# A change to a kernel

A Trainium2 kernel in raw Bass. Each change is traced through the code before it is run; then its result is given, and at the end why.

## The inputs

From the reference program:

~~~python
kernel_name = 'mk_sandwich_d1_jaxref_r4_e4b3e1'
~~~

The reference program's inputs, by name, type and shape:

~~~text
L0_attn_x: float32 [8, 512, 256]
L0_attn_W_qkv: float32 [768, 256]
L0_attn_W_o: float32 [256, 256]
L0_attn_W_LTM: float32 [16, 16, 16]
L0_attn_V_gs: float32 [16]
L0_attn_V_T0: float32 [16]
L0_attn_beta_tau: float32 [16]
L0_attn_beta_gm: float32 [16]
L0_attn_C_ch: float32 [16]
L0_attn_gamma: float32 [16]
L0_attn_alpha_ppd: float32 [1]
L0_attn_IC_threshold: float32 [1]
L0_ffn_W_fc: float32 [1024, 256]
L0_ffn_W_proj: float32 [256, 1024]
~~~

## The kernel

This version passes the check below. Parts that the changes do not touch are left out, as marked.

~~~python
from contextlib import ExitStack
import numpy as np
import concourse.bass as bass
from concourse import mybir
F32 = mybir.dt.float32
F32R = mybir.dt.float32r
BF16 = mybir.dt.bfloat16
ALU = mybir.AluOpType
ACT = mybir.ActivationFunctionType
AX = mybir.AxisListType
B, L, D, H, DK, F = 8, 512, 256, 16, 16, 1024
P = 128
# ... lines 13 to 19 left out
HS = SLOTS // HALVES
# ... lines 21 to 25 left out
STEPS, BETA, THRESHOLD = 5, 0.9, 1.0
def spike_count(y):
    mem, spikes = np.float32(0), 0
    for _ in range(STEPS):
# ... lines 30 to 33 left out
def spike_drives():
    out = []
    for k in range(1, STEPS + 1):
# ... lines 37 to 44 left out
def step_features(s):
    j = s % HS
    first = j // 2 + 8 * (j % 2)
    return s // HS, (first, first + 4)
def build(nc, x, w_qkv, w_o, w_fc, w_proj, w_ltm, head_params, shared_params, ident, head_mask, pick, out):
    ctx = ExitStack()
    with ctx:
# ... lines 52 to 90 left out
        passed = sb("passed", [P, TILES, D])
        total = {n: sb(f"total{n}", [P, TILES]) for n in (1, 4)}
        minus_mean = {4: sb("minus_mean4", [P, TILES])}
        minus_mean_x = [sb(f"minus_mean_x{i}", [P, TILES]) for i in range(3)]
        minus_half = sb("minus_half", [P, TILES])
        xa = sb("xa", [P, TILES, D])
        xf = sb("xf", [P, KT, L])
        xt = sb("xt", [P, 2, KT, L], F32R)
        kc = sb("kc", [P, L])
        ksq = sb("ksq", [P, L])
        kdev = sb("kdev", [P, TILES * HH])
        krd = sb("krd", [P, TILES * HH])
        krx = sb("krx", [P, TILES, DK, HH])
        kf = sb("kf", [P, L])
        qf = sb("qf", [P, HALVES, L])
        vf = sb("vf", [P, HALVES, L])
        vrep = sb("vrep", [P, NV, L])
        v_rows = nc.dram_tensor("v_rows", (2 * HALVES, P, L), F32, kind="Internal").ap()
        state = sb("state", [P, NS, 2, L])
        prod = sb("prod", [P, NZ, 2, L])
        yt = sb("yt", [P, HALVES, L])
        oo = sb("oo", [P, TILES, D])
        x1 = [sb(f"x1_{i}", [P, TILES, D]) for i in range(2)]
        x1f = sb("x1f", [P, KT, L])
        x1t = sb("x1t", [P, 2, KT, L], F32R)
        hr = sb("hr", [P, 2, L])
        ht = sb("ht", [P, FT, L])
        yf = sb("yf", [P, TILES, D])
        spk = sb("spk", [P, TILES, D])
        sign = sb("sign", [P, 2, STEPS, 2, D], BF16)
        drive_sb = sb("drive_sb", [P, STEPS])
        ident_b = sb("ident_b", [P, P], BF16)
        wfc_raw = ht[:, :, :].rearrange("p f l -> p (f l)")[:, 0:KT * F].rearrange("p (t n) -> p t n", t=KT)
        wqkv_raw = state[:, :, :, :].rearrange("p z i l -> p (z i l)")[:, 0:KT * 3 * D].rearrange(
            "p (t n) -> p t n", t=KT)
        p_u = [ps(f"p_u{i}", [P, L]) for i in range(NU)]
        p_k = ps("p_k", [P, L])
        p_y = ps("p_y", [P, L])
        p_a = ps("p_a", [P, L])
        p_c = [ps(f"p_c{i}", [P, L]) for i in range(2)]
        S = {name: sem(name) for name in """
            x_in wv_in wkq_in params_in tables_in weights_in again_in out_done
            setup_ready setup_exp wv_high wv_low wk_high wk_low wq_high wq_low wide_high wide_low
            halves_set ones_ready wv_mean wv_centred wkq_mean wkq_centred wide_mean wide_copied wide_centred wo_mean wo_centred tables_done setup_step
            n1_stats n1_sum n1_mean n1_var n1_dev n1_step n1_done  xt_turned xt_done xt_high xt_low
            k_proj k_sq k_var k_dev k_rdev k_spread k_scale k_done k_bank  v_proj v_done  q_proj q_done
            v_out hebb_done state_done prod_done sum_done y_done
            o_proj o_done n2_var n2_dev n2_step n2_done x1_done
            n3_var n3_dev n3_step n3_done  x1_turned x1t_done x1t_high x1t_low
            up_done relu_done h_done down_done yf_done
            sign_done count_done spk_done n4_stats n4_mean n4_var n4_dev n4_step n4_offset n4_done pool_step res_done
            tail_out tail_x1 tail_var2 tail_dev2 tail_var3 tail_dev3 tail_n3 tail_turned tail_high tail_low tail_up tail_relu tail_h
            tail_down tail_prod tail_var4 tail_dev4 tail_offset tail_norm4 tail_sum tail_res tail_step""".split()}
        v_in = [sem(f"v_in{i}") for i in range(NV)]
        def at(value):
            return max(value, 0) if isinstance(value, int) else value
        def run(iteration):
            iteration(0, True, False, False, True)
            iteration(1, True, True, False, True)
            iteration(2, True, True, True, True)
            for g in range(3, B - 1):
                iteration(g, True, True, True, True)
            iteration(B - 1, True, True, True, False)
        def tokens(u):
            return slice(u * P, (u + 1) * P)
        def heads_inside(a):
            return a.rearrange("(h e) n -> e h n", e=DK)
        def heads_first(w):
            return w.rearrange("p (c h e) -> p c h e", h=HH, e=DK)
        def heads_last(w):
            return w.rearrange("p (c e h) -> p c h e", h=HH, e=DK)
        def by_tile(a, b):
            return a[b * L:(b + 1) * L, :].rearrange("(u p) d -> p u d", p=P)
        LAST = B - 1
        def pair_cols(pair):
            return slice(2 * pair * P, 2 * (pair + 1) * P)
        def part(bank, i):
            return bank[:, i * D:(i + 1) * D]
        turn_bank = [p_a, p_y]
        TAIL_SET = {2: 1, 3: 2, 4: 1}
        up_bank = [p_u[2], p_k, p_u[0], p_u[1]]
        down_bank = [p_a, p_y, p_u[2], p_k]
        PASSES = ((0, 0), (0, 1), (1, 0))
        block = ctx.enter_context(nc.Block())
        @block.sync
        def _(sp):
            w_rows = w_qkv.rearrange("(t p) n -> p t n", p=P)
            sp.dma_start(xa[:, :, :], by_tile(x, 0)).then_inc(S["x_in"], 16)
            sp.dma_start(ident_sb[:, :], ident).then_inc(S["tables_in"], 16)
            sp.dma_start(wqkv_raw[:, :, 2 * D:3 * D], w_rows[:, :, 2 * D:3 * D]).then_inc(S["wv_in"], 16)
            sp.dma_start(wqkv_raw[:, :, 0:2 * D], w_rows[:, :, 0:2 * D]).then_inc(S["wkq_in"], 16)
            sp.dma_start(wfc_raw, w_fc.rearrange("(t p) n -> p t n", p=P)).then_inc(S["weights_in"], 16)
            sp.dma_start(wo_sb[:, :, :], w_o.rearrange("(t p) n -> p t n", p=P)).then_inc(S["weights_in"], 16)
            sp.dma_start(wproj_sb[:, :, :], w_proj.rearrange("(t p) n -> p t n", p=P)).then_inc(S["weights_in"], 16)
            def load_x(b):
                sp.wait_ge(S["xt_turned"], at(KT * b))
                sp.dma_start(xa[:, :, :], by_tile(x, b)).then_inc(S["x_in"], 16)
            def store_v(b, half):
                sp.wait_ge(S["v_done"], at(2 * b + half + 1))
                sp.dma_start(v_rows[(2 * b + half) % 4], vf[:, half, :]).then_inc(S["v_out"], 16)
            def spread_v(b, s):
                half, features = step_features(s)
                if s % HS == 0:
                    sp.wait_ge(S["v_out"], 16 * (2 * b + half + 1))
                for i, d in enumerate(features):
                    n = 2 * (SLOTS * b + s) + i
                    sp.wait_ge(S["hebb_done"], at(n - NV + 1))
                    rows = v_rows[(2 * b + half) % 4, d * HH:(d + 1) * HH, :]
                    sp.dma_start(vrep[:, n % NV, :], rows.unsqueeze(0).broadcast_to([DK, HH, L])).then_inc(
                        v_in[n % NV], 16)
            def store_out(b):
                sp.wait_ge(S["res_done"], at(b + 1))
                sp.dma_start(by_tile(out, b), x1[b % 2][:, :, :]).then_inc(S["out_done"], 16)
            def load_again(b):
                sp.wait_ge(S["out_done"], at(16 * (b - 1)))
                sp.dma_start(x1[b % 2][:, :, :], by_tile(x, b)).then_inc(S["again_in"], 16)
            load_x(1)
            store_v(0, 0)
            for g in range(B):
                for s in range(SLOTS):
                    spread_v(g, s)
                    if s == 4: store_v(g, 1)
                    if s == 2 and g >= 3: store_out(g - 3)
                    if s == 5 and g >= 1: load_again(g - 1)
                    if s == 6 and g == LAST:
                        sp.wait_ge(S["xt_turned"], KT * B)
                        sp.dma_start(xa[:, :, :], by_tile(x, LAST)).then_inc(S["again_in"], 16)
                    if s == 13 and g < B - 1: store_v(g + 1, 0)
                    if s == 12 and g < B - 2: load_x(g + 2)
            store_out(B - 3)
            store_out(B - 2)
            for u in range(TILES):
                if u < TILES - 1:
                    sp.wait_ge(S["tail_sum"], u + 1)
                else:
                    sp.wait_ge(S["tail_res"], 1)
                row = LAST * L + u * P
                sp.dma_start(out[row:row + P, :], xa[:, u, :]).then_inc(S["out_done"], 16)
            sp.wait_ge(S["out_done"], 16 * (LAST + TILES))
        @block.tensor
        def _(pe):
            def turn_x(b, t):
                pe.wait_ge(S["k_done"], at(2 * b))
                pe.wait_ge(S["xt_done"], at(KT * b + t))
                pe.wait_ge(S["n1_done"], at(TILES * (b + 1)))
                for u in range(TILES):
                    last = pe.transpose(p_a[:, tokens(u)], xa[:, u, t * P:(t + 1) * P], ident_sb[:, :])
                last.then_inc(S["xt_turned"], 1)
            def project(b, first_col, done, bank=p_a):
                for t in range(KT):
                    for i, j in PASSES:
                        last = pe.matmul(bank[:, :], wqkv_s[:, i, t, first_col:first_col + P], xt[:, j, t, :],
                                         start=(t == i == j == 0), stop=(t == KT - 1 and i == 1))
                last.then_inc(S[done], 1)
            def project_v(b, half):
                pe.wait_ge(S["xt_low"], at(KT * (b + 1)))
                pe.wait_ge(S["k_done"], at(2 * b + half))
                if half == 0: pe.wait_ge(S["x1t_done"], at(KT * (b - 1) - 1))
                project(b, 2 * D + half * P, "v_proj")
            def project_k(b, half):
                pe.wait_ge(S["v_done"], at(2 * b + half + 1))
                project(b, D + half * P, "k_proj")
            def project_q(b, half):
                pe.wait_ge(S["k_dev"], at(2 * b + half + 1))
                project(b, half * P, "q_proj")
            def key_variance(b, half):
                pe.wait_ge(S["k_sq"], at(2 * b + half + 1))
                for u in range(TILES):
# ... lines 259 to 268 left out
            def sums(b, m):
# ... lines 270 to 275 left out
                if b == LAST and m == HS - 1:
                    pe.wait_ge(S["prod_done"], SLOTS * B - 1)
# ... lines 278 to 302 left out
            def count_spikes(b, pair):
                pe.wait_ge(S["sign_done"], at(2 * b + pair + 1))
                pe.wait_ge(S["yf_done"], at(TILES * b + 3 + pair))
                if pair == 1: pe.wait_ge(S["x1t_done"], KT * (b + 2))
                for j in range(STEPS):
                    last = pe.matmul(p_c[(pair + 1) % 2][:, :], ident_b[:, :], sign[:, pair, j, :, :],
                                     start=(j == 0), stop=(j == STEPS - 1))
                last.then_inc(S["count_done"], 1)
            def turn_x1(b, t):
                pe.wait_ge(S["n3_done"], at(TILES * (b + 1)))
                pe.wait_ge(S["k_done"], min(2 * (b + 2), 2 * B))
                pe.wait_ge(S["xt_done"], min(KT * (b + 3), KT * B))
# ... lines 315 to 350 left out
            def count_last():
                pe.wait_ge(S["sign_done"], 2 * (LAST - 1))
                pe.wait_ge(S["x1t_high"], KT * LAST)
                for j in range(STEPS):
                    last = pe.matmul(p_a[:, :], ident_b[:, :], sign[:, 1, j, :, :], start=(j == 0),
                                     stop=(j == STEPS - 1))
# ... lines 357 to 362 left out
            pe.wait_ge(S["wv_in"], 16)
            column_means(p_u[0][:, 0:D], wqkv_raw[:, :, 2 * D:3 * D], "wv_mean")
            pe.wait_ge(S["wkq_in"], 16)
            column_means(p_u[1][:, 0:2 * D], wqkv_raw[:, :, 0:2 * D], "wkq_mean")
            pe.wait_ge(S["tables_in"], 32)
# ... lines 368 to 378 left out
            def iteration(g, now, before, two_before, after):
                b, b1, b2 = g + 1, g - 1, g - 2
                for s in range(SLOTS):
                    if g == 0 and s == 1:
                        pe.wait_ge(S["weights_in"], 48)
# ... lines 384 to 392 left out
                    if before and s in (0, 1): sums(b1, 6 + s)
                    if now and s >= 4 and s % 2 == 0: sums(g, (s - 4) // 2)
                    if now:
                        if s == 0: project_v(g, 1)
                        if s == 1: project_k(g, 1)
                        if s == 1 and two_before: up(b2, 7)
                        if s == 2: key_variance(g, 1)
                    if before and s == 2:
# ... lines 401 to 405 left out
                    if two_before and 3 <= s < 7: down(b2, s - 3, before)
# ... lines 407 to 411 left out
                    if two_before and s == 8: count_spikes(b2, 0)
                    if two_before and after and s == 10: count_spikes(b2, 1)
                    if before and s == 9:
                        turn_x1(b1, 0)
                        turn_x1(b1, 1)
                    if after and not before and s == 11: key_variance(b, 0)
                    if after and not before and s == 13: key_scale(b, 0)
                    if before and after:
# ... lines 420 to 439 left out
            def tail_out(pair):
                pe.wait_ge(S["y_done"], 2 * B)
# ... lines 442 to 482 left out
        def _(act):
            act.dma_start(wt[:, :], heads_inside(w_ltm)).then_inc(S["params_in"], 16)
            act.dma_start(hp[:, :, :].rearrange("p n t -> p (n t)"),
                          heads_inside(head_params.rearrange("p n t -> p (n t)"))).then_inc(S["params_in"], 16)
            act.dma_start(shp[:, :], shared_params).then_inc(S["params_in"], 16)
            act.dma_start(mask_sb[:, :], heads_inside(head_mask)).then_inc(S["tables_in"], 16)
            act.wait_ge(S["setup_ready"], 1)
            nc.scalar.activation(zt[:, :], absv[:, :], ACT.Exp, scale=-1.0).then_inc(S["setup_exp"], 1)
            def deviation(n, b):
                act.wait_ge(S[f"n{n}_var"], at(b + 1))
                eps = eps_sb[:, 0:1] if n < 4 else eps_sb[:, 2:3] if b == LAST - 1 else eps_sb[:, 1:2]
                nc.scalar.activation(dev[n - 1][:, :], squares[n][:, :], ACT.Sqrt, bias=eps, scale=1.0 / D).then_inc(
                    S[f"n{n}_dev"], 1)
            def total_x(b):
                act.wait_ge(S["x_in"], 16 * (b + 1))
                for u in range(TILES):
                    last = nc.scalar.activation(passed[:, u, :], xa[:, u, :], ACT.Identity, accum_out=total[1][:, u:u + 1])
# ... lines 500 to 503 left out
            def squares_x(b):
                act.wait_ge(S["n1_mean"], b + 1)
                for u in range(TILES):
                    last = nc.scalar.activation(passed[:, u, :], xa[:, u, :], ACT.Square, bias=minus_mean_x[b % 3][:, u:u + 1],
                                                accum_out=squares[1][:, u:u + 1])
                last.then_inc(S["n1_var"], 1)
            def norm(n, b, src, dst, used, count):
                act.wait_ge(S[f"n{n}_step"], at(b + 1))
                act.wait_ge(S[used], at(count))
# ... lines 513 to 520 left out
            def copy(src, dst, ready, count, done):
                act.wait_ge(S[ready], at(count))
                nc.scalar.copy(dst, src).then_inc(S[done], 1)
            def norm1(b):
                norm(1, b, xa, xa, "x_in", 16 * (b + 1))
# ... lines 526 to 546 left out
            def copy_key(b):
                act.wait_ge(S["hebb_done"], DK * (2 * b + 1))
                copy(kf[:, :], p_k[:, :], "k_done", 2 * b + 2, "k_bank")
            def copy_q(b, half):
                act.wait_ge(S["prod_done"], at(SLOTS * (b - 1) + HS * (half + 1)))
                copy(p_a[:, :], qf[:, half, :], "q_proj", 2 * b + half + 1, "q_done")
            def copy_y(b, half):
                act.wait_ge(S["o_proj"], at(2 * b))
                copy(p_y[:, :], yt[:, half, :], "sum_done", HS * b + 4 * (half + 1), "y_done")
            def copy_o(b, t):
                act.wait_ge(S["x1_turned"], at(KT * b))
                copy(p_c[(t + 1) % 2][:, :], oo[:, 2 * t:2 * t + 2, :].rearrange("p u d -> p (u d)"), "o_proj",
                     2 * b + t + 1, "o_done")
            def squares_o(b):
                act.wait_ge(S["o_done"], 2 * (b + 1))
                for u in range(TILES):
                    last = nc.scalar.activation(passed[:, u, :], oo[:, u, :], ACT.Square,
                                                accum_out=squares[2][:, u:u + 1])
                last.then_inc(S["n2_var"], 1)
            def squares_x1(b):
                act.wait_ge(S["n1_mean"], b + 1)
                act.wait_ge(S["x1_done"], b + 1)
                for u in range(TILES):
                    last = nc.scalar.activation(passed[:, u, :], x1[b % 2][:, u, :], ACT.Square,
                                                bias=minus_mean_x[b % 3][:, u:u + 1], accum_out=squares[3][:, u:u + 1])
                last.then_inc(S["n3_var"], 1)
            def copy_x1t(b, t):
                act.wait_ge(S["x1t_low"], at(KT * (b - 1) + t + 1))
                copy((p_a if t == 0 else p_c[0])[:, :], x1f[:, t, :], "x1_turned", KT * b + t + 1, "x1t_done")
                copy(x1f[:, t, :], x1t[:, 0, t, :], "x1t_done", KT * b + t + 1, "x1t_high")
            def hidden(b, f):
                act.wait_ge(S["up_done"], at(FT * b + f + 1))
                act.wait_ge(S["h_done"], at(FT * b + f - 1))
                nc.scalar.activation(hr[:, f % 2, :], p_c[(f + 1) % 2][:, :], ACT.Relu).then_inc(S["relu_done"], 1)
                act.wait_ge(S["relu_done"], at(FT * b + f + 1))
                nc.scalar.activation(ht[:, f, :], hr[:, f % 2, :], ACT.Square).then_inc(S["h_done"], 1)
            def copy_count_last():
                act.wait_ge(S["res_done"], LAST - 2)
                copy(p_a[:, :], spk[:, 2:4, :].rearrange("p u d -> p (u d)"), "count_done", 2 * (LAST - 1), "spk_done")
# ... lines 586 to 598 stand in the diff
                     "count_done", 2 * b + pair + 1, "spk_done")
            def total_count(b, pair):
                act.wait_ge(S["res_done"], at(b))
                act.wait_ge(S["n4_offset"], at(b))
                act.wait_ge(S["count_done"], 2 * b + pair + 1)
                for i in range(2):
                    u = 2 * pair + i
                    last = nc.scalar.activation(spk[:, u, :], part(p_c[(pair + 1) % 2], i), ACT.Identity,
                                                accum_out=total[4][:, u:u + 1])
                last.then_inc(S["spk_done"], 1)
                act.wait_ge(S["spk_done"], 2 * b + pair + 1)
                tiles = slice(2 * pair, 2 * pair + 2)
                nc.scalar.activation(minus_mean[4][:, tiles], total[4][:, tiles], ACT.Identity, scale=-1.0 / D).then_inc(
                    S["n4_mean"], 1)
            def squares_count(b, pair):
                act.wait_ge(S["n4_mean"], 2 * b + pair + 1)
                for u in (2 * pair, 2 * pair + 1):
                    last = nc.scalar.activation(passed[:, u, :], spk[:, u, :], ACT.Square, bias=minus_mean[4][:, u:u + 1],
                                                accum_out=squares[4][:, u:u + 1])
                if pair == 1: last.then_inc(S["n4_var"], 1)
            def centre_out():
                act.wait_ge(S["wo_mean"], 1)
                for half in range(HALVES):
                    last = nc.scalar.activation(wo_sb[:, half, :], wo_sb[:, half, :], ACT.Identity,
                                                bias=osum[:, half:half + 1])
                last.then_inc(S["wo_centred"], 1)
            act.wait_ge(S["n1_var"], 1)
            nc.scalar.activation(dev[0][:, :], moments[0][:, :, 1], ACT.Sqrt, bias=eps_sb[:, 0:1]).then_inc(S["n1_dev"], 1)
            nc.scalar.activation(minus_mean_x[0][:, :], moments[0][:, :, 0], ACT.Identity, scale=-1.0).then_inc(
                S["n1_mean"], 1)
            norm1(0)
            act.wait_ge(S["wv_centred"], 1)
            nc.scalar.copy(wqkv_s[:, 0, :, 2 * D:3 * D], wqkv_raw[:, :, 2 * D:3 * D]).then_inc(S["wv_high"], 1)
            copy_xt(0, 0)
            copy_xt(0, 1)
            act.wait_ge(S["wkq_centred"], 1)
            for t in range(KT):
                last = nc.scalar.copy(heads_last(wqkv_s[:, 0, t, D:2 * D]), heads_first(wqkv_raw[:, t, D:2 * D]))
            last.then_inc(S["wk_high"], 1)
# ... lines 638 to 645 left out
            nc.scalar.activation(ret[:, :], goc[:, :], ACT.Exp, scale=-1.0)
            nc.scalar.activation(signm[:, :], marg[:, :], ACT.Tanh).then_inc(S["setup_exp"], 1)
            copy(p_c[1][:, :], qf[:, 0, :], "q_proj", 1, "q_done")
            def iteration(g, now, before, two_before, after):
                b, b1, b2 = g + 1, g - 1, g - 2
                for s in range(SLOTS):
                    if g == 0 and s in (3, 4):
                        copy(p_c[s - 3][:, :], hr[:, s - 3, :], "wide_mean", s - 2, "wide_copied")
                    if g == 0 and s == 9:
                        act.wait_ge(S["wide_centred"], 2)
                        nc.scalar.copy(wfc_s[:, 0, :, :], wfc_raw).then_inc(S["wide_high"], 1)
                    if g == 0 and s == 15: centre_out()
                    if s == 0:
                        if after: total_x(b)
                        if now: copy_v(g, 1)
                        if two_before: hidden(b2, 6)
                    if s == 1:
                        if now: square_k(g, 1)
                        if two_before: hidden(b2, 7)
                    if s == 2:
                        if before: copy_y(b1, 1)
                        if now: key_deviation(g, 1)
                        if after:
                            squares_x(b)
                            deviation(1, b)
                    if s == 3:
                        if before:
                            copy_o(b1, 0)
                            copy_o(b1, 1)
                        if now: copy_q(g, 1)
                        if before:
                            squares_o(b1)
                            deviation(2, b1)
                    if s == 4:
                        if now: spread_k(g, 1)
                        if after: norm1(b)
                        if two_before: copy_yf(b2, 0)
                    if s == 5:
# ... lines 684 to 698 stand in the diff
                        if before: norm(3, b1, x1[b1 % 2], oo, "x1_done", b1 + 1)
                    if s == 9:
                        if two_before and after: total_count(b2, 0)
                        if two_before and not after: copy_count(b2, 0)
                        if before:
                            copy_x1t(b1, 0)
                            copy_x1t(b1, 1)
                        if two_before: signs(b2, 1)
                        if two_before and after: squares_count(b2, 0)
                    if s == 10:
                        if after: copy_v(b, 0)
                        if two_before and after:
                            total_count(b2, 1)
                            squares_count(b2, 1)
                        if not after:
                            hidden(b1, 0)
                            hidden(b1, 1)
                    if s == 11:
                        if now: copy_y(g, 0)
                        if after: square_k(b, 0)
                        if two_before and after: deviation(4, b2)
                        if before and after: hidden(b1, 0)
                        if after: key_deviation(b, 0)
                        if before and after: hidden(b1, 1)
                        if before: hidden(b1, 2)
                        if not after: hidden(b1, 3)
                    if s == 12 and not after:
                        hidden(b1, 4)
                        hidden(b1, 5)
                    if s == 13:
                        if after:
                            copy_q(b, 0)
                            spread_k(b, 0)
                        if before and after:
                            hidden(b1, 3)
                            hidden(b1, 4)
                        if not after:
                            hidden(b1, 6)
                            hidden(b1, 7)
                            copy_count_last()
                    if s == 14 and two_before and after: norm4(b2)
                    if before and after and s == 15: hidden(b1, 5)
# ... lines 741 to 743 left out
            def tail_deviation(n, first, count, number):
                act.wait_ge(S[f"tail_var{n}"], number)
                tiles = slice(first, first + count)
# ... lines 747 to 764 left out
            deviation(4, LAST - 2)
# ... lines 766 to 777 left out
            deviation(4, LAST - 1)
# ... lines 779 to 783 left out
        def _(dve):
# ... lines 785 to 790 left out
            def statistics(n, b, src, ready, count):
                dve.wait_ge(S[ready], at(count))
# ... lines 793 to 802 left out
            def scales(n, b):
                dve.wait_ge(S[f"n{n}_dev"], at(b + 1))
                dve.wait_ge(S[f"n{n}_done"], at(TILES * b))
                v.reciprocal(rdev[n - 1][:, :], dev[n - 1][:, :]).then_inc(S[f"n{n}_step"], 1)
            def mean_out():
                dve.wait_ge(S["weights_in"], 48)
# ... lines 809 to 840 left out
            v.memset(eps_sb[:, 1:2], LN_EPS * (2 * STEPS) ** 2)
            v.memset(eps_sb[:, 2:3], LN_EPS * STEPS ** 2)
            for j in range(STEPS):
# ... lines 844 to 848 left out
            dve.wait_ge(S["params_in"], 48)
# ... lines 850 to 856 left out
            statistics(1, 0, xa, "x_in", 16)
            moments_of(1, 0)
            scales(1, 0)
# ... lines 860 to 869 left out
            dve.wait_ge(S["tables_in"], 32)
            dve.wait_ge(S["wkq_in"], 16)
# ... lines 872 to 902 left out
            step(v.scalar_tensor_tensor(sp_v[:, :], vn[:, :], 0.0, t2[:, :], ALU.max, ALU.add))
            step(v.reciprocal(rch[:, :], hp[:, 4, :]))
            for half in range(HALVES):
                hs = slice(half * DK, (half + 1) * DK)
                step(v.tensor_scalar(t0[:, hs], sp_v[:, hs], hp[:, 2, half:half + 1], None, ALU.mult))
                v.tensor_scalar(goc[:, hs], t0[:, hs], rch[:, half:half + 1], None, ALU.mult)
                last = v.tensor_scalar(marg[:, hs], t0[:, hs], shp[:, 1:2], shp[:, 0:1], ALU.subtract, ALU.mult)
            last.then_inc(S["setup_ready"], 1)
            key_reciprocal(0, 0)
            step(v.tensor_scalar(t1[:, :], zt[:, :], 1.0, None, ALU.add))
            step(v.reciprocal(t1[:, :], t1[:, :]))
            step(v.scalar_tensor_tensor(t2[:, :], vn[:, :], 0.0, zt[:, :], ALU.is_ge, ALU.max))
            step(v.tensor_tensor(t1[:, :], t1[:, :], t2[:, :], ALU.mult))
            norm_k(0, 0)
            dve.wait_ge(S["setup_exp"], 2)
            def tables():
                for half in range(HALVES):
                    hs = slice(half * DK, (half + 1) * DK)
                    step(v.scalar_tensor_tensor(t0[:, hs], sp_v[:, hs], hp[:, 3, half:half + 1], t1[:, hs], ALU.mult,
                                                ALU.mult))
                for half in range(HALVES):
                    hs = slice(half * DK, (half + 1) * DK)
                    step(v.scalar_tensor_tensor(coef[:, hs], signm[:, hs], hp[:, 5, half:half + 1], t0[:, hs], ALU.mult,
                                                ALU.mult))
                mask = mask_sb[:, :].unsqueeze(1)
                for half in range(HALVES):
                    hs = slice(half * DK, (half + 1) * DK)
                    v.tensor_tensor(wblk[:, half, :, :], mask.broadcast_to([P, DK, HH]),
                                    wt[:, hs].unsqueeze(2).broadcast_to([P, DK, HH]), ALU.mult)
                    for dl in range(4):
                        by_group = coef[:, hs].rearrange("p (g l) -> p g l", g=GRP)[:, :, dl]
                        last = v.tensor_tensor(summer[:, half, dl, :, dl * HH:(dl + 1) * HH],
                                               mask.broadcast_to([P, GRP, HH]),
                                               by_group.unsqueeze(2).broadcast_to([P, GRP, HH]), ALU.mult)
                last.then_inc(S["tables_done"], 1)
            def iteration(g, now, before, two_before, after):
                b, b1, b2 = g + 1, g - 1, g - 2
                for s in range(SLOTS):
                    first = s % HS == 0
# ... lines 942 to 957 stand in the diff
                    if after and s == 15: norm_k(b, 0)
            run(iteration)
            tail_steps = [0]
            def tail_step(ins):
                tail_steps[0] += 1
                ins.then_inc(S["tail_step"], 1)
                dve.wait_ge(S["tail_step"], tail_steps[0])
            def tail_moments(n, first, count, srcs):
                k = TAIL_SET[n]
                for u, src in zip(range(first, first + count), srcs):
                    last = v.bn_stats(stats[k][:, u, :], src)
                tail_step(last)
                for u in range(first, first + count):
                    last = v.bn_aggr(moments[k][:, u, :], stats[k][:, u, :])
                last.then_inc(S[f"tail_var{n}"], 1)
            def tail_reciprocal(n, first, count, number):
                dve.wait_ge(S[f"tail_dev{n}"], number)
                tiles = slice(first, first + count)
                k = TAIL_SET[n]
                tail_step(v.reciprocal(rdev[k][:, tiles], dev[k][:, tiles]))
            def tail_attention_moments(pair):
                dve.wait_ge(S["tail_out"], pair + 1)
                dve.wait_ge(S["n2_var"], LAST)
                tail_moments(2, 2 * pair, 2, [part(p_u[pair], i) for i in range(2)])
            def tail_attention(pair):
                dve.wait_ge(S["n2_done"], TILES * LAST)
                tail_reciprocal(2, 2 * pair, 2, pair + 1)
                dve.wait_ge(S["again_in"], 16 * B)
                for i in range(2):
                    u = 2 * pair + i
                    last = v.scalar_tensor_tensor(xa[:, u, :], part(p_u[pair], i), rdev[1][:, u:u + 1],
                                                  xa[:, u, :], ALU.mult, ALU.add)
                last.then_inc(S["tail_x1"], 1)
                dve.wait_ge(S["tail_x1"], pair + 1)
                dve.wait_ge(S["n3_var"], LAST)
                tail_moments(3, 2 * pair, 2, [xa[:, 2 * pair + i, :] for i in range(2)])
            def tail_norm3(pair):
                dve.wait_ge(S["n3_done"], TILES * LAST)
                tail_reciprocal(3, 2 * pair, 2, pair + 1)
                dve.wait_ge(S["x1_turned"], KT * LAST)
                for u in (2 * pair, 2 * pair + 1):
                    last = v.tensor_scalar(oo[:, u, :], xa[:, u, :], rdev[2][:, u:u + 1], None, ALU.mult)
                last.then_inc(S["tail_n3"], 1)
            def tail_low(pair):
                dve.wait_ge(S["tail_high"], pair + 1)
                dve.wait_ge(S["up_done"], FT * LAST)
                v.tensor_tensor(x1t[:, 1, :, pair_cols(pair)],
                                turn_bank[pair][:, :].rearrange("p (t l) -> p t l", t=KT),
                                x1t[:, 0, :, pair_cols(pair)].bitcast(F32), ALU.subtract).then_inc(S["tail_low"], 1)
            def tail_square(n):
                dve.wait_ge(S["tail_relu"], n + 1)
                dve.wait_ge(S["down_done"], TILES * LAST)
                v.tensor_tensor(ht[:, n, :], up_bank[n % 4][:, :], hr[:, n % 2, :], ALU.mult).then_inc(S["tail_h"], 1)
            def last_read():
                dve.wait_ge(S["state_done"], 2 * SLOTS * B)
                dve.wait_ge(S["sum_done"], HS * LAST + HS - 2)
                dve.wait_ge(S["q_done"], 2 * B)
                s = SLOTS - 1
                v.tensor_tensor(prod[:, s % NZ, :, :], state[:, s % NS, :, :],
                                qf[:, s // HS, :].unsqueeze(1).broadcast_to([P, 2, L]), ALU.mult).then_inc(
                    S["tail_prod"], 1)
            def count_rest(pair, j):
                tiles = slice(2 * pair, 2 * pair + 2)
                if j == 0:
                    dve.wait_ge(S["yf_done"], TILES * (LAST - 1) + 2 * (pair + 1))
                    dve.wait_ge(S["res_done"], LAST - 1)
                    tail_step(v.tensor_scalar(spk[:, tiles, :], yf[:, tiles, :], DRIVES[0], None, ALU.is_gt))
                    return
                last = v.scalar_tensor_tensor(spk[:, tiles, :], yf[:, tiles, :], DRIVES[j], spk[:, tiles, :], ALU.is_gt,
                                              ALU.add)
                if j < STEPS - 1:
# ... lines 1029 to 1031 left out
            def tail_count(u):
# ... lines 1033 to 1035 left out
                for j in range(1, STEPS):
                    tail_step(v.scalar_tensor_tensor(yf[:, u, :], drive, DRIVES[j], yf[:, u, :], ALU.is_gt, ALU.add))
            def tail_spikes(u):
# ... lines 1039 to 1044 left out
                else:
                    tail_step(v.tensor_scalar(yf[:, u, :], yf[:, u, :], mean, scale, ALU.subtract, ALU.mult))
                    v.tensor_tensor(xa[:, u, :], xa[:, u, :], yf[:, u, :], ALU.add).then_inc(S["tail_res"], 1)
# ... lines 1048 to 1050 left out
            scales(4, LAST - 2)
# ... lines 1052 to 1059 left out
            for j in range(STEPS):
                count_rest(0, j)
            for n in range(FT):
                tail_square(n)
                if n < STEPS: count_rest(1, n)
            statistics(4, LAST - 1, spk, "spk_done", 2 * LAST)
            tail_count(0)
            scales(4, LAST - 1)
# ... lines 1068 to 1072 left out
        def _(pool):
# ... lines 1074 to 1082 left out
            def add_attention(b):
                pool.wait_ge(S["n2_done"], at(TILES * (b + 1)))
                pool.wait_ge(S["again_in"], at(16 * (b + 1)))
                p.tensor_tensor(x1[b % 2][:, :, :], x1[b % 2][:, :, :], oo[:, :, :], ALU.add).then_inc(S["x1_done"], 1)
# ... lines 1087 to 1089 left out
            def rest(value, high, low, ready, count, done):
                pool.wait_ge(S[ready], at(count))
# ... lines 1092 to 1104 left out
                pool.wait_ge(S["n4_stats"], b - LAST + 3)
                pool.wait_ge(S[f"n{n}_dev"], at(b))
                means = [stats[n - 1][:, :, i] for i in (1, 4)]
                sums = [stats[n - 1][:, :, i] for i in (2, 5)]
                if n == 4:
                    p.tensor_tensor(twice_mean[:, :], means[0], means[1], ALU.add)
                p.tensor_tensor(squares[n][:, :], sums[0], sums[1], ALU.add)
                step(p.tensor_tensor(spread[n][:, :], means[0], means[1], ALU.subtract))
                step(p.tensor_tensor(spread[n][:, :], spread[n][:, :], eight[:, :], ALU.mult))
                step(p.tensor_tensor(spread[n][:, :], spread[n][:, :], spread[n][:, :], ALU.mult))
                p.tensor_tensor(squares[n][:, :], squares[n][:, :], spread[n][:, :], ALU.add).then_inc(S[f"n{n}_var"], 1)
            def spike_offsets(b):
                pool.wait_ge(S["n4_step"], at(b + 1))
                pool.wait_ge(S["n4_done"], at(TILES * b))
                if b < LAST - 2:
                    p.tensor_tensor(nmr[:, :], minus_mean[4][:, :], rdev[3][:, :], ALU.mult).then_inc(S["n4_offset"], 1)
                    return
                step(p.tensor_tensor(twice_mean[:, :], twice_mean[:, :], minus_half[:, :], ALU.mult))
                p.tensor_tensor(nmr[:, :], twice_mean[:, :], rdev[3][:, :], ALU.mult).then_inc(S["n4_offset"], 1)
            pool.wait_ge(S["halves_set"], 1)
            low_x(0, 0)
            low_x(0, 1)
            def centre_wide(part):
                cols = slice(part * L, (part + 1) * L)
                pool.wait_ge(S["wide_copied"], part + 1)
                p.tensor_tensor(wfc_raw[:, :, cols], wfc_raw[:, :, cols],
                                hr[:, part, :].unsqueeze(1).broadcast_to([P, KT, L]), ALU.subtract).then_inc(
                    S["wide_centred"], 1)
            def low_wide(t, part):
                cols = slice(part * L, (part + 1) * L)
                rest(wfc_raw[:, t, cols], wfc_s[:, 0, t, cols], wfc_s[:, 1, t, cols], "wide_high", 1, "wide_low")
            def iteration(g, now, before, two_before, after):
                b, b1, b2 = g + 1, g - 1, g - 2
                for s in range(SLOTS):
                    if two_before and after and s == 14: spike_offsets(b2)
                    if not after and s == 9:
                        low_x1(b1, 0)
                        low_x1(b1, 1)
                    if s > 0 and now: read(g, s - 1)
# ... lines 1144 to 1150 stand in the diff
                        low_x1(b1, 1)
                    if two_before and after and s == 15: add_feed_forward(b2)
            run(iteration)
            for b in (LAST - 2, LAST - 1):
                moments_of(4, b)
                spike_offsets(b)
                add_feed_forward(b)
            for u in range(TILES - 1):
                pool.wait_ge(S["tail_norm4"], u + 1)
                p.tensor_tensor(xa[:, u, :], xa[:, u, :], yf[:, u, :], ALU.add).then_inc(S["tail_sum"], 1)
def constants():
    ident = np.eye(P, dtype=np.float32)
    head_of = np.arange(P) // DK
    head_mask = (head_of[:, None] == np.arange(HH)[None, :]).astype(np.float32)
    pick = np.zeros((P, DK, P), np.float32)
    for d in range(DK):
        pick[d * HH + head_of, d, np.arange(P)] = 1.0
    return ident, head_mask, pick
def kernel(**inputs):
    import concourse.bacc as _bacc
    from concourse import mybir as _mybir
    from concourse.bass_utils import run_bass_kernel_spmd as _run
    a = {k: np.asarray(v) for k, v in inputs.items()}
    def by_value_feature(w):
        return w.reshape(HALVES, HH, DK, -1).transpose(0, 2, 1, 3).reshape(D, -1)
    w_qkv = a["L0_attn_W_qkv"]
    w_qkv = np.concatenate([w_qkv[:2 * D], by_value_feature(w_qkv[2 * D:])]).T
    w_o = by_value_feature(a["L0_attn_W_o"].T)
    w_ltm = a["L0_attn_W_LTM"].reshape(HALVES, HH, DK, DK).transpose(1, 3, 0, 2).reshape(P, HALVES * DK)
    names = ["V_gs", "V_T0", "beta_tau", "beta_gm", "C_ch", "gamma"]
    by_head = np.stack([a["L0_attn_" + n].reshape(HALVES, HH).T for n in names], 1)
    head_params = np.repeat(by_head, DK, 0)
    shared = np.broadcast_to(np.concatenate([a["L0_attn_alpha_ppd"], a["L0_attn_IC_threshold"]])[None], (P, 2))
    ident, head_mask, pick = constants()
    given = {
        "x": a["L0_attn_x"].reshape(B * L, D), "w_qkv": w_qkv, "w_o": w_o, "w_fc": a["L0_ffn_W_fc"].T,
        "w_proj": a["L0_ffn_W_proj"].T, "w_ltm": w_ltm, "head_params": head_params, "shared_params": shared,
        "ident": ident, "head_mask": head_mask, "pick": pick,
    }
# ... lines 1190 to 1196 left out
    out = nc.dram_tensor("out", (B * L, D), _mybir.dt.float32, kind="ExternalOutput").ap()
    build(nc, *args, out)
    r = _run(nc, [arrays], core_ids=[0])
    return r.results[0]["out"].reshape(B, L, D)
~~~

## The check

Each version is built for the chip and then run in the instruction-level simulator with its race detector on. The run must end, and the outputs must be finite and agree with the reference within bounds. A version can fail by a data race, a semaphore race, a deadlock, NaN or inf, wrong values, a read of memory that it has not written, or a refusal by the build. The simulator fills memory that was never written with NaN and refuses most reads of bytes that still belong to an earlier tile.

## Change 1, to the kernel above

~~~diff
--- before.py
+++ after.py
@@ -586,13 +586,13 @@
             def copy_yf(b, u):
                 act.wait_ge(S["sign_done"], at(2 * (b - 1) + u // 2 + 1))
                 copy(p_c[(u + 1) % 2][:, 0:D], yf[:, u, :], "down_done", TILES * b + u + 1, "yf_done")
-            def signs(b, pair):
+            def signs(b, pair, first=0, count=STEPS):
                 act.wait_ge(S["yf_done"], at(TILES * b + 2 * (pair + 1)))
                 act.wait_ge(S["count_done"], at(2 * (b - 1) + pair + 1))
-                for j in range(STEPS):
+                for j in range(first, first + count):
                     last = nc.scalar.activation(sign[:, pair, j, :, :], yf[:, 2 * pair:2 * pair + 2, :], ACT.Sign,
                                                 bias=drive_sb[:, j:j + 1], scale=BELOW_ONE)
-                last.then_inc(S["sign_done"], 1)
+                if first + count == STEPS: last.then_inc(S["sign_done"], 1)
             def copy_count(b, pair):
                 act.wait_ge(S["res_done"], at(b))
                 copy(p_c[(pair + 1) % 2][:, :], spk[:, 2 * pair:2 * pair + 2, :].rearrange("p u d -> p (u d)"),
@@ -684,15 +684,16 @@
                         if before: norm(2, b1, oo, oo, "x1_done", b1)
                         if two_before:
                             copy_yf(b2, 1)
-                            signs(b2, 0)
+                            signs(b2, 0, 0, 1)
                     if s == 6:
+                        if before:
+                            squares_x1(b1)
+                            deviation(3, b1)
                         if two_before: copy_yf(b2, 2)
                     if s == 7:
                         if now: copy_key(g)
-                        if before:
-                            squares_x1(b1)
-                            deviation(3, b1)
                         if after: copy_xt(b, 0)
+                        if two_before: signs(b2, 0, 1, 4)
                     if s == 8:
                         if after: copy_xt(b, 1)
                         if two_before: copy_yf(b2, 3)
@@ -942,16 +943,16 @@
                     if now and not first: hebbian(g, s, 0)
                     if s > 0 and now: scan(g, s - 1, 1)
                     if s == 0 and before: scan(b1, SLOTS - 1, 1)
-                    if before and s == 8: scales(3, b1)
                     if now:
                         if first: hebbian(g, s, 0)
                         hebbian(g, s, 1)
                         scan(g, s, 0)
                     if g == 0 and s == 1: tables()
-                    if after and s == 3: scales(1, b)
                     if now and s == 4: key_reciprocal(g, 1)
+                    if after and s == 4: scales(1, b)
                     if before and s == 5: scales(2, b1)
                     if now and s == 6: norm_k(g, 1)
+                    if before and s == 8: scales(3, b1)
                     if two_before and after and s == 13: scales(4, b2)
                     if g == 0 and s == 13: mean_out()
                     if after and s == 13: key_reciprocal(b, 0)
@@ -1144,7 +1145,7 @@
                     if g == 0 and s in (5, 6): centre_wide(s - 5)
                     if g == 0 and 10 <= s < 14: low_wide((s - 10) // 2, s % 2)
                     if s == 0 and before: read(b1, SLOTS - 1)
-                    if before and s == 6: add_attention(b1)
+                    if before and s == 5: add_attention(b1)
                     if after and s in (7, 9): low_x(b, (s - 7) // 2)
                     if before and after and s == 10:
                         low_x1(b1, 0)
~~~

### Trace

1. The hunks, in order.
   - `signs` gains `first` and `count`. It touches `sign[:, pair, j]`, reads `yf`, and increments `sign_done` only when `first + count == STEPS`.
   - ACT s=5 issues `signs(b2, 0, 0, 1)`. ACT s=6 now begins with `squares_x1(b1)` and `deviation(3, b1)` (`x1`, `passed`, `squares[3]`, `dev[2]`, `n3_var`, `n3_dev`), moved from s=7. ACT s=7 ends with `signs(b2, 0, 1, 4)`.
   - DVE: `scales(3, b1)` stays in s=8 but moves behind the hebbian and scan calls. `scales(1, b)` moves from s=3 to s=4, behind `key_reciprocal(g, 1)`.
   - Pool: `add_attention(b1)` moves from s=6 to s=5 (`x1[b1 % 2]`, `oo`, `x1_done`).

2. Does the split cover every drive exactly once? `range(0, 1)` gives j=0 and `range(1, 5)` gives j=1..4. The first call has 0+1=1, so no increment; the second has 1+4=5, so one increment. `signs(b2, 1)` keeps its defaults: 0+5=5, one increment. Each batch that goes through `signs` still adds 2 to `sign_done`. Pair 0 is issued at s=7 and pair 1 at s=9, so the order of the increments also stays. The `two_before` guard matches on both calls, for g=2, a middle g=4 and g=7. Counts close.

3. Can `count_spikes(b2, 0)` read `sign[:, 0, 0]` before it is written? It waits on `sign_done` ≥ 2·b2+1. The increment sits on j=4, issued after j=0 on ACT, whose queue the Trainium skill's PSUM page calls strict FIFO. Even in the old loop only the last of the five carried the increment, and now a whole slot of waited ACT work lies between j=0 and j=4. The overwrite side: both calls wait on `count_done` ≥ 2(b2−1)+1, which is 1 for b2=1, so the matmuls of the previous batch have read pair 0.

4. Can `yf[:, 0:2, :]` change between s=5 and s=7? In between ACT issues `copy_yf(b2, 2)`, which writes only `yf[:, 2, :]` and waits on `sign_done` ≥ 2(b2−1)+2 = 2·b2. That asks for the two signs of the previous batch, not for the delayed one, so there is no self-block. The next writers of tiles 0 and 1 are `copy_yf(b2+1, 0)` and `copy_yf(b2+1, 1)`, both waiting on `sign_done` ≥ 2·b2+1, met only after j=4. Both reads are protected.

5. Does delaying `sign_done` close a cycle with PE? PE reaches `count_spikes(b2, 0)` at s=8, after `sums(g, 2)`. ACT needs `copy_key(g)` and `copy_xt(b, 0)` before the second signs call. `copy_key` waits on `hebb_done` ≥ 16(2g+1), all hebbians of slots 0..7, and on `k_done` 2g+2, from DVE s=6. `copy_xt(b, 0)` takes the result of `turn_x(b, 0)`; the line that issues this turn is left out. Its printed waits are `k_done` ≥ 2b and `n1_done` ≥ 4(b+1), met by DVE s=6 and ACT s=4, so nothing printed makes it need a spike count. The printed line before `count_spikes` is `down(b2, s - 3, before)` for s=3..6, and an unprinted group follows it; the exact place cannot be confirmed. In g=7 `after` is false and the turn is not needed at all. No printed cycle.

6. Pool at s=5: is the input of `add_attention(b1)` reachable? It waits on `n2_done` ≥ 4·g and `again_in` ≥ 16·g. Pool first issues `read(g, 4)`, because the read line precedes it. ACT issues `norm(2, b1, oo, oo, "x1_done", b1)` at the start of s=5, needing `n2_step` from `scales(2, b1)` at DVE s=5. Its `x1_done` count is b1, not b1+1, so it does not wait on the add. DVE before that point issues hebbian and scan for slot 5; state is recycled by reads no later than `read(g, 4)`, already issued. `n2_dev` comes from ACT s=3. This chain moves.

7. The other wait is `again_in`. SP issues `load_again(g-1)` at s=5, after `spread_v(g, 5)`. For g=1 that spread has n=42 and 43 and waits on `hebb_done` ≥ 44−NV at most, so DVE must have gone no further than its first hebbian in slot 5. `load_again` itself waits on `out_done` ≥ 16(g−2); for g=4 that is 32, from `store_out(0)` at g=3 and `store_out(1)` at SP s=2 of g=4, which need `res_done` 2, added by Pool at s=15 of g=3. SP s=4 needs `v_done` 2g+2, from ACT s=0. None of these lies behind Pool s=5. The wait closes for the first, middle and last g.

8. Does the earlier add race on data? It reads `oo` after `n2_done` shows all four tiles, and `x1[b1 % 2]` after the full multiple of 16 of the reload. Next writer of `oo` is `norm(3, b1, ...)`, which waits on `x1_done` ≥ b1+1. The Pool pitfall in the Trainium skill's GPSIMD page, one core reading another's fresh partitions, does not arise: the add reads no output of the preceding read of `state`.

9. `squares_x1(b1)` at ACT s=6 waits on `n1_mean` ≥ g and `x1_done` ≥ g, so both sources exist. With g=4 it uses `minus_mean_x[0]`; `total_x(5)` works with index 2, so that buffer is not overwritten. `passed` was last written by `squares_o(b1)` at s=3, followed by `deviation(2, b1)` waiting on `n2_var`. `dev[2]` was last read by `scales(3, b1-1)`, whose `n3_step` ACT awaited in `norm(3, b1-1)`. `deviation(3, b1)` waits on `n3_var` before reading the accumulators. Clean.

10. Did `copy_key(g)` now behind `squares_x1` form a loop? `x1_done` comes from Pool s=5, which steps 6 and 7 trace to DVE s=5 and SP s=5. Those precede any need of `k_bank`, used for the second half from slot 8. It costs time only.

11. DVE s=8: `norm(3, b1)` on ACT s=8 waits for `n3_step`, now behind `hebbian(g, 8, ...)`. That hebbian can need `k_bank` (ACT s=7) and `v_in` of half 1 (`store_v(g, 1)` at SP s=4), and the scan behind it a state slot. If the slot needs `read(g, 6)`, Pool issues it at s=7 before `low_x(b, 0)`; if Pool stands in `low_x(b, 0)`, that feeds on `copy_xt(b, 0)` from ACT s=7. All precede ACT s=8's norm.

12. Could the hebbian of slot 8 have depended silently on the `n3_dev` wait that used to stand ahead of it? Its body is left out. In g=0 `before` is false and no `scales(3)` ran there, yet `p_k` was still rewritten before slot 8, so the ordering on `p_k` had to come from another wait.

13. `scales(1, b)` at DVE s=4: ACT s=4 issues `spread_k(g, 1)` and then `norm1(b)`. `key_reciprocal(g, 1)` uses `k_dev` from ACT s=2, so DVE reaches the scales without ACT's norm. `norm1` waits on `n1_step` ≥ b+1 (2 for g=0), so the later place cannot expose a stale `rdev[0]`. `scales(2, b1)` still follows at s=5. PE's `turn_x(b, t)` waits on `n1_done`.

14. No operand, buffer, bank or semaphore is new, and every moved increment keeps its count. The riskiest access is the earlier Pool read of `x1` and `oo`, closed by `pool.wait_ge(S["n2_done"], at(TILES * (b + 1)))` and the `again_in` wait. The remaining doubt is the unprinted place of `turn_x` relative to the delayed `sign_done`. The forecast is a pass.

Verdict before the run: it passes the check (chance of passing: 90 in 100).

### Result

The version failed with a semaphore race.

~~~text
SemaphoreRace: Pool (I-6828) waits for semaphore $106 again_in >= 112, which can be met by SP (I-615) (incremented it to 112) and also by SP (I-621) (incremented it to 128): on hardware the wait may pass after either.
~~~

## Trying a fix

In iteration 7 `add_attention(6)` on Pool waits for `again_in` ≥ 16·7 = 112. SP's I-615, `load_again(6)` in slot 5, brings it to 112; I-621, the reload of `xa` in slot 6, brings it to 128. The reload waits only for `xt_turned` and for earlier hebbians, so it follows neither Pool's wait nor I-615's completion, and engines of both DMAs can fill one count. The moved line `if before and s == 5: add_attention(b1)` set it off. In slot 6 the add stood behind `read(g, 5)`, which likely needs `scan(g, 5, 1)`; DVE issues that behind `hebbian(g, 6, 0)` and its `v_in`, filled by a DMA queued behind I-615. Slot 5 lacks that order. The repair can put I-621 after Pool's wait; `x1_done` ≥ 7 does, and keeps the add early.

~~~diff
--- before.py
+++ after.py
@@ -215,4 +215,5 @@
                     if s == 6 and g == LAST:
                         sp.wait_ge(S["xt_turned"], KT * B)
+                        sp.wait_ge(S["x1_done"], LAST)
                         sp.dma_start(xa[:, :, :], by_tile(x, LAST)).then_inc(S["again_in"], 16)
                     if s == 13 and g < B - 1: store_v(g + 1, 0)
~~~

`add_attention(6)` raises `x1_done` to 7 only after its own wait on `again_in`, so the increment to 128 now follows that wait. The new risk is a deadlock: SP stops before spreading slot 7. Pool's add needs `read(7, 4)`, the second norm behind DVE slot 5, and I-615, and SP has issued the spreads through slot 6 by then. Nothing printed closes a cycle. Earlier reloads are one iteration apart. A hidden second fault remains possible. Chance of passing: 87 in 100.

The patched version passed the check.

The passing run confirms that the added wait closes the race; no chip run was made. It cures the fault and keeps the early add, but SP's `xa` reload and the spreads behind it now wait for Pool. "waits only for `xt_turned` and for earlier hebbians" is false: SP had also waited on `out_done`, `v_done`, `res_done` and `v_out`. The account of the old order guesses at `read`, `scan` and `hebbian`, whose bodies are left out.

## Why change 1 failed

The rule, settled from the tools' source: an increment that a `>=` wait did not count is safe if it is ordered after that wait or after the increments that the wait counted. The unchanged lines gave the reload neither through SP's printed waits. What protected slot 6 was likely the completion of a later spread, whose increments follow the earlier DMA's on each engine; that rests on left-out bodies.

The result on a chip could be wrong. The Trainium skill's DMA page says that completions of a later DMA on a shared semaphore can fill the count before the earlier one has landed. Pool could then add onto partly stale `x1[0]`, and the late data could overwrite the sum. Not run on a chip.

The trace in hindsight. Step 7 went wrong. It showed that `again_in` would reach its count and ended "The wait closes for the first, middle and last g", without asking which increments could supply the count. It never visited the slot 6 `xa` load under `g == LAST`, the other incrementer.

Step 8 repeated the fault: it took "the full multiple of 16" as proof that the reload had landed, which the DMA page denies when two DMAs in flight share a semaphore. Step 14 named this very wait as the closing line.

Step 7's words on `hebb_done` ≥ 44−NV, "DVE must have gone no further", hold only as a statement of how much progress the wait asks for; the wait sets no upper limit on DVE. Step 5 gave two printed waits of `turn_x` and left out the third, `pe.wait_ge(S["xt_done"], at(KT * b + t))`, which for t=0 asks only for the copies of earlier batches. Step 6 claimed that state slots were recycled "by reads no later than `read(g, 4)`", though `NS` and the body of `scan` are not printed.

To carry over. When a change moves a `>=` wait on a DMA semaphore, list every DMA that increments it, including one under a last-iteration guard, and check that each later increment is ordered after the wait or after the increments that the wait counts, or that the waiting engine already knows the counted ones complete. Reaching the count does not show which DMA landed.
